# A change to a kernel

A Trainium2 kernel in raw Bass. Each change is traced through the code before it is run; then its result is given, and at the end why.

## The inputs

From the reference program:

~~~python
kernel_name = 'mk_conv_attn_hybrid_d2_conv_nhwc256_r2_bd814d'
~~~

The reference program's inputs, by name, type and shape:

~~~text
x: float32 [4, 32, 32, 128]
L0_conv_Wq: float32 [128, 128]
L0_conv_Wk: float32 [128, 128]
L0_conv_Wv: float32 [128, 128]
L0_conv_w_lr: float32 [128]
L0_conv_w_forget: float32 [128]
L0_conv_w_eta: float32 [128]
L0_conv_w1_0: float32 [128, 256]
L0_conv_w2_0: float32 [256, 128]
L0_conv_w1_1: float32 [128, 256]
L0_conv_w2_1: float32 [256, 128]
L1_attn_Wt: float32 [128, 32]
L1_attn_Wx: float32 [128, 32]
L1_attn_bh: float32 [32]
L1_attn_Wa: float32 [32, 1]
L1_attn_ba: float32 [1]
L1_ffn_Wr: float32 [128, 8]
L1_ffn_br: float32 [8]
L1_ffn_ln_g: float32 [8, 128]
L1_ffn_ln_b: float32 [8, 128]
L1_ffn_W1: float32 [8, 128, 512]
L1_ffn_b1: float32 [8, 512]
L1_ffn_W2: float32 [8, 512, 128]
L1_ffn_b2: float32 [8, 128]
~~~

## The kernel

This version passes the check below. Parts that the changes do not touch are left out, as marked.

~~~python
from contextlib import ExitStack
import concourse.bass as bass
from concourse import mybir
F32 = mybir.dt.float32
ALU = mybir.AluOpType
ACT = mybir.ActivationFunctionType
AX = mybir.AxisListType
B, T, C, D = 4, 32, 32, 128
S = T * C
NT = B * S // 128
DE = 256
NC_E = DE // 128
U = 32
WIN = 32
E = 8
H = 512
MAX_LR = 0.1
GELU_C = 0.7978845608028654
GELU_A = 0.044715
C_ID, C_MEAN, C_GRP, C_BAND, C_EDGE, C_RANK, C_SEL = 0, 128, 256, 384, 544, 800, 808
C_ALL = C_SEL + 512
PARAMS = ("21", "11", "10", "20")
def prepare(nc, st, sb, inp, consts):
    sem = lambda name: st.enter_context(nc.semaphore(name))
    NP = 3 * D + 3
    with ExitStack() as ctx:
        xs = ctx.enter_context(nc.sbuf_tensor("xs", [128, T, 128], F32))
        xf = ctx.enter_context(nc.sbuf_tensor("xf", [128, T, B, C], F32))
        xg = ctx.enter_context(nc.sbuf_tensor("xg", [128, T, B, C], F32))
        proj = ctx.enter_context(nc.sbuf_tensor("proj", [128, T, NP], F32))
        wcat = ctx.enter_context(nc.sbuf_tensor("wcat", [128, NP], F32))
        bst = ctx.enter_context(nc.sbuf_tensor("bst", [128, B, 2, 6], F32))
        mv = ctx.enter_context(nc.sbuf_tensor("mv", [128, B, 2], F32))
        me = ctx.enter_context(nc.sbuf_tensor("me", [128, B, 2], F32))
        ge = ctx.enter_context(nc.sbuf_tensor("ge", [128, B, 2], F32))
        gvar = ctx.enter_context(nc.sbuf_tensor("gvar", [128, B], F32))
        gsd = ctx.enter_context(nc.sbuf_tensor("gsd", [128, B], F32))
        grs = ctx.enter_context(nc.sbuf_tensor("grs", [128, B], F32))
        gneg = ctx.enter_context(nc.sbuf_tensor("gneg", [128, B], F32))
        ss = ctx.enter_context(nc.sbuf_tensor("ss", [128, T, 2], F32))
        sn = ctx.enter_context(nc.sbuf_tensor("sn", [128, T, 2], F32))
        sig = ctx.enter_context(nc.sbuf_tensor("sig", [128, 3, T], F32))
        ps = [ctx.enter_context(nc.psum_tensor(f"pp{i}", [128, 512], F32)) for i in range(8)]
        load_x, load_c, load_w, load_p = sem("load_x"), sem("load_c"), sem("load_w"), sem("load_p")
# ... lines 45 to 51 left out
        with nc.Block() as block:
            @block.sync
            def _(sp):
                xv = inp["x"].rearrange("b t c d -> b c t d")
                for b in range(B):
                    sp.dma_start(xs[32 * b:32 * b + 32, :, :], xv[b]).then_inc(load_x, 16)
                sp.dma_start(sb["cst"][:, :], consts).then_inc(load_c, 16)
                sp.dma_start(sb["x1"][:, :, :], inp["x"].rearrange("b t c d -> (b t c) d").rearrange("(n p) d -> p n d", p=128)).then_inc(sb["load_xb"], 16)
            @block.scalar
            def _(act):
                for a, k in ((0, "L0_conv_Wq"), (128, "L0_conv_Wk"), (256, "L0_conv_Wv")):
                    act.dma_start(wcat[:, a:a + 128], inp[k]).then_inc(load_w, 16)
                for i, k in enumerate(("L0_conv_w_lr", "L0_conv_w_forget", "L0_conv_w_eta")):
                    act.dma_start(wcat[:, 384 + i:385 + i], inp[k].rearrange("(d a) -> d a", a=1)).then_inc(load_w, 16)
                for k, src in (("10", "L0_conv_w1_0"), ("11", "L0_conv_w1_1")):
                    act.dma_start(sb["first" + k][:, :], inp[src]).then_inc(load_p, 16)
                for k, src in (("20", "L0_conv_w2_0"), ("21", "L0_conv_w2_1")):
                    act.dma_start(sb["first" + k][:, :].rearrange("p (h d) -> p h d", h=2),
                                  inp[src].rearrange("(h p) d -> p h d", p=128)).then_inc(load_p, 16)
                for g in range(T // 4):
                    act.wait_ge(xt_done, g + 1)
                    nc.scalar.copy(xf[:, 4 * g:4 * g + 4, :, :].rearrange("p t b c -> p (t b c)"), ps[g % 4][:, :]).then_inc(xf_ready, 1)
                act.wait_ge(gn_chain, 5)
                nc.scalar.activation(gsd[:, :], gvar[:, :], ACT.Sqrt).then_inc(gn_sqrt, 1)
                for t in range(T):
                    act.wait_ge(proj_done, t + 1)
                    nc.scalar.copy(proj[:, t, :], ps[t % 4][:, 0:NP]).then_inc(proj_ready, 1)
                act.wait_ge(proj_ready, T)
                nc.scalar.activation(xs[:, :, :], proj[:, :, 0:128], ACT.Square).then_inc(sq_ready, 1)
                act.wait_ge(xg_ready, B)
                nc.scalar.activation(xf[:, :, :, :].rearrange("p t b c -> p t (b c)"), proj[:, :, 128:256], ACT.Square).then_inc(sq_ready, 1)
                act.wait_ge(nrm_chain, 1)
                nc.scalar.activation(sn[:, :, :], ss[:, :, :], ACT.Sqrt).then_inc(nrm_sqrt, 1)
                nc.scalar.activation(sig[:, :, :], proj[:, :, 384:387].rearrange("p t g -> p g t"), ACT.Sigmoid).then_inc(sig_ready, 1)
                for g in range(T // 4):
                    act.wait_ge(qk_turned, 2 * g + 2)
                    nc.scalar.copy(sb["kf"][:, 4 * g:4 * g + 4, :].rearrange("p t n -> p (t n)"), ps[4 + g % 2][:, :]).then_inc(qk_ready, 1)
                act.wait_ge(load_p, 16 * 4)
            @block.tensor
            def _(pe):
                cst = sb["cst"]
                ident = cst[:, C_ID:C_ID + 128]
                pe.wait_ge(load_c, 16)
                pe.wait_ge(load_x, 64)
                for t in range(T):
                    if t % 4 == 0 and t >= 16:
                        pe.wait_ge(xf_ready, t // 4 - 3)
                    i = nc.tensor.transpose(ps[(t // 4) % 4][:, 128 * (t % 4):128 * (t % 4) + 128], xs[:, t, :], ident)
                    if t % 4 == 3:
                        i.then_inc(xt_done, 1)
                pe.wait_ge(gn_chain, 3)
                pe.wait_ge(xf_ready, T // 4)
                nc.tensor.matmul(ps[7][:, 0:2 * B], cst[:, C_GRP:C_GRP + 128],
                                 me[:, :, :].rearrange("p b s -> p (b s)"), start=True, stop=True).then_inc(gn_sum, 1)
                pe.wait_ge(xg_ready, B)
                pe.wait_ge(load_w, 16 * 6)
                for t in range(T):
                    if t >= 4:
                        pe.wait_ge(proj_ready, t - 3)
                    nc.tensor.matmul(ps[t % 4][:, 0:NP], xg[:, t, :, :].rearrange("p b c -> p (b c)"), wcat[:, :],
                                     start=True, stop=True).then_inc(proj_done, 1)
                pe.wait_ge(sig_ready, 1)
                for b in range(B):
                    nc.tensor.matmul(ps[6][:, 64 * b:64 * b + 64], cst[:, C_SEL + 128 * b:C_SEL + 128 * b + 128],
                                     sig[:, 1:3, :].rearrange("p g t -> p (g t)"), start=True, stop=True)
                nc.tensor.matmul(ps[6][:, 256:256 + T], cst[:, C_MEAN:C_MEAN + 128], sig[:, 0, :],
                                 start=True, stop=True).then_inc(gate_done, 1)
                pe.wait_ge(qk_normed, 1)
                for g in range(T // 4):
                    if g >= 2:
                        pe.wait_ge(qk_ready, g - 1)
                    for j in range(2):
                        if g >= 2:
                            pe.wait_ge(q_copied, g - 1)
                        for i in range(4):
                            t = 4 * g + i
                            src = proj[:, t, 0:128] if j == 0 else sb["ktok"][:, t, :]
                            m = nc.tensor.transpose(ps[(0 if j == 0 else 4) + g % 2][:, 128 * i:128 * i + 128], src, ident)
                        m.then_inc(qk_turned, 1)
            @block.vector
            def _(dve):
# ... lines 133 to 170 left out
                dve.wait_ge(nrm_sqrt, 1)
                nc.vector.tensor_scalar(sn[:, :, :], sn[:, :, :], 1e-12, None, ALU.max).then_inc(nrm_chain, 1)
                dve.wait_ge(nrm_chain, 2)
                nc.vector.reciprocal(sn[:, :, :], sn[:, :, :]).then_inc(nrm_chain, 1)
# ... lines 175 to 180 left out
                for b in range(B):
                    nc.vector.tensor_copy(sb["coef"][:, :, b], gates[:, b, 1, :])
                    nc.vector.tensor_scalar(sb["coef"][:, :, 4 + b], gates[:, b, 0, :], -1.0, 1.0, ALU.mult, ALU.add)
                nc.vector.tensor_scalar(sb["coef"][:, :, 8], ps[6][:, 256:256 + T], -MAX_LR * 2.0 / (C * D), None, ALU.mult).then_inc(coef_ready, 1)
                dve.wait_ge(coef_ready, 1)
                nc.vector.tensor_tensor(sb["vs"][:, :, :], proj[:, :, 256:384], sb["coef"][:, :, 8:9].to_broadcast([128, T, 128]), ALU.mult)
# ... lines 187 to 190 left out
def learn(nc, st, sb):
    sem = lambda name: st.enter_context(nc.semaphore(name))
    with ExitStack() as ctx:
        def buf(name, shape):
            return ctx.enter_context(nc.sbuf_tensor("l_" + name, shape, F32))
        W = {k: sb["w" + k] for k in PARAMS}
        M = {k: buf("m" + k, [128, B, 256]) for k in PARAMS}
        WT = {k: buf("wt" + k, [128, B, 256]) for k in ("21", "11", "20")}
        Q = {k: buf("q" + k, [128, B, 256]) for k in ("21", "11", "20")}
# ... lines 200 to 208 left out
        def bank(name, n=1):
            return ctx.enter_context(nc.psum_tensor("lp_" + name, [128, 512 * n], F32))
        ps_a, ps_b, ps_h, ps_t = bank("a"), bank("b"), bank("h"), bank("t")
# ... lines 212 to 224 left out
        w_ready = {k: sem("l_w" + k) for k in PARAMS}
# ... lines 226 to 231 left out
        def grad_bank(b):
            return ps_g[b // 2][:, 512 * (b % 2):512 * (b % 2) + 256]
        def rows(b):
            return slice(32 * b, 32 * b + 32)
        def step_of(t, k):
            return sb[k][:, bass.ds(t, 1), :].rearrange("p a n -> p (a n)")
        with nc.Block() as block:
            @block.gpsimd
            def _(pool):
                def update(t, k, n, q):
                    for h in range(2):
                        pool.wait_ge(mom_ready, t * 16 + 16 + 4 * (n - 1) + 2 * h + 2)
                        pool.wait_ge(kept, t * 3 + q)
                        b = slice(2 * h, 2 * h + 2)
                        nc.gpsimd.tensor_tensor(W[k][:, b, :], Q[k][:, b, :], M[k][:, b, :], ALU.add).then_inc(w_ready[k], 1)
                nc.gpsimd.tensor_copy(kt[:, :], sb["kf"][:, 0, :]).then_inc(kt_in, 1)
                with pool.Fori(0, T) as t:
                    pool.wait_ge(mm_done, t * 7 + A0)
                    nc.gpsimd.tensor_copy(kt[:, :], sb["kf"][:, bass.ds(t + 1, 1), :].rearrange("p a n -> p (a n)")).then_inc(kt_in, 1)
                    update(t, "21", G21, 1)
                    update(t, "11", G11, 2)
                    update(t, "20", G20, 3)
# ... lines 254 to 479 left out
def read_out(nc, st, sb, inp):
    sem = lambda name: st.enter_context(nc.semaphore(name))
    with ExitStack() as ctx:
        def buf(name, shape):
            return ctx.enter_context(nc.sbuf_tensor("r_" + name, shape, F32))
# ... lines 485 to 489 left out
        ps_a0, ps_a1 = (ctx.enter_context(nc.psum_tensor("rp_a" + n, [128, 1024], F32)) for n in "01")
        ps_h, ps_z, ps_x = (ctx.enter_context(nc.psum_tensor("rp_" + n, [128, 512], F32)) for n in "hzx")
# ... lines 492 to 494 left out
        a0_done, h_done, a1_done, z_done, x_done = (sem("r_" + n) for n in ("a0", "h", "a1", "z", "x"))
        g0_ready, g1_ready, h_ready, z_ready = (sem("r_" + n) for n in ("g0r", "g1r", "hr", "zr"))
        x1_ready, st_ready, mv_ready = sem("r_x1"), sem("r_st"), sem("r_mv")
        N = B * S // 512
        order = ("10", "20", "11", "21")
        def q(n):
            return sb["qf"][:, n // 2, 16 * (n % 2):16 * (n % 2) + 16, :].rearrange("p t c -> p (t c)")
        with nc.Block() as block:
            @block.scalar
            def _(act):
                for k in range(N + 2):
                    if k < N:
                        act.wait_ge(a0_done, k + 1)
                        if k >= 2:
                            act.wait_ge(h_done, k - 1)
                        nc.scalar.activation(g0[k % 2][:, :], ps_a0[:, :], ACT.Gelu_apprx_tanh).then_inc(g0_ready, 1)
                    if k >= 2:
                        n = k - 2
                        act.wait_ge(a1_done, n + 1)
                        if n >= 2:
                            act.wait_ge(z_done, n - 1)
                        nc.scalar.activation(g1[n % 2][:, :], ps_a1[:, :], ACT.Gelu_apprx_tanh).then_inc(g1_ready, 1)
            @block.tensor
            def _(pe):
                ident = sb["cst"][:, C_ID:C_ID + 128]
                for i, k, p in ((2, "20", ps_z), (4, "21", ps_x)):
                    pe.wait_ge(wf_ready, i)
                    for h in range(2):
                        m = nc.tensor.transpose(p[:, 128 * h:128 * h + 128], wm[k][:, 128 * h:128 * h + 128], ident)
                    m.then_inc(wm_turned, 1)
                for k in range(N + 4):
                    if k < N:
                        pe.wait_ge(wf_ready, 1)
                        if k >= 1:
                            pe.wait_ge(g0_ready, k)
                        for h in range(2):
                            i = nc.tensor.matmul(ps_a0[:, 512 * h:512 * h + 512], wf["10"][:, 128 * h:128 * h + 128], q(k),
                                                 start=True, stop=True)
                        i.then_inc(a0_done, 1)
                    if 1 <= k <= N:
                        n = k - 1
                        pe.wait_ge(wt_copied, 1)
                        pe.wait_ge(g0_ready, n + 1)
                        if n >= 1:
                            pe.wait_ge(h_ready, n)
                        for h in range(2):
                            i = nc.tensor.matmul(ps_h[:, :], wf["20"][:, 128 * h:128 * h + 128], g0[n % 2][:, 512 * h:512 * h + 512],
                                                 start=h == 0, stop=h == 1)
                        i.then_inc(h_done, 1)
                    if 2 <= k <= N + 1:
                        n = k - 2
                        pe.wait_ge(wf_ready, 3)
                        pe.wait_ge(h_ready, n + 1)
                        if n >= 1:
                            pe.wait_ge(g1_ready, n)
                        for h in range(2):
                            i = nc.tensor.matmul(ps_a1[:, 512 * h:512 * h + 512], wf["11"][:, 128 * h:128 * h + 128], h1[n % 4][:, :],
                                                 start=True, stop=True)
                        i.then_inc(a1_done, 1)
                    if 3 <= k <= N + 2:
                        n = k - 3
                        pe.wait_ge(wt_copied, 2)
                        pe.wait_ge(g1_ready, n + 1)
                        if n >= 1:
                            pe.wait_ge(z_ready, n)
                        for h in range(2):
                            i = nc.tensor.matmul(ps_z[:, :], wf["21"][:, 128 * h:128 * h + 128], g1[n % 2][:, 512 * h:512 * h + 512],
                                                 start=h == 0, stop=h == 1)
                        i.then_inc(z_done, 1)
                    if 4 <= k:
                        n = k - 4
                        pe.wait_ge(z_ready, n + 1)
                        if n >= 1:
                            pe.wait_ge(x1_ready, n)
                        for i in range(4):
                            m = nc.tensor.transpose(ps_x[:, 128 * i:128 * i + 128], z[n % 2][:, 128 * i:128 * i + 128], ident)
                        m.then_inc(x_done, 1)
            @block.vector
            def _(dve):
                for i, k in enumerate(order):
                    w = wm.get(k, wf[k])
                    nc.vector.tensor_reduce(w[:, :], sb["w" + k][:, :, :].rearrange("p b n -> p n b"), AX.X, ALU.add).then_inc(wf_sum, 1)
                    dve.wait_ge(wf_sum, i + 1)
                    nc.vector.tensor_scalar(w[:, :], w[:, :], 1.0 / B, None, ALU.mult).then_inc(wf_ready, 1)
                    if k in wm:
                        dve.wait_ge(wm_turned, 1 if k == "20" else 2)
                        nc.vector.tensor_copy(wf[k][:, :], ps_z[:, 0:256] if k == "20" else ps_x[:, 0:256]).then_inc(wt_copied, 1)
                for k in range(1, N + 5):
                    if k <= N:
                        n = k - 1
                        dve.wait_ge(h_done, n + 1)
                        if n >= 4:
                            dve.wait_ge(a1_done, n - 3)
                            dve.wait_ge(z_ready, n - 3)
                        nc.vector.tensor_tensor(h1[n % 4][:, :], ps_h[:, :], q(n), ALU.add).then_inc(h_ready, 1)
                    if 3 <= k <= N + 2:
                        n = k - 3
                        dve.wait_ge(z_done, n + 1)
                        dve.wait_ge(h_ready, n + 1)
                        if n >= 2:
                            dve.wait_ge(x_done, n - 1)
                        nc.vector.tensor_tensor(z[n % 2][:, :], ps_z[:, :], h1[n % 4][:, :], ALU.add).then_inc(z_ready, 1)
                    if 4 <= k <= N + 3:
                        n = k - 4
                        dve.wait_ge(x_done, n + 1)
                        dve.wait_ge(sb["load_xb"], 16)
                        x1 = sb["x1"][:, 4 * n:4 * n + 4, :].rearrange("p t f -> p (t f)")
                        nc.vector.tensor_tensor(x1, ps_x[:, :], x1, ALU.add).then_inc(x1_ready, 1)
                    if 5 <= k:
                        n = k - 5
                        dve.wait_ge(x1_ready, n + 1)
                        for i in range(4):
                            m = nc.vector.bn_stats(bst[:, 4 * n + i, :], sb["x1"][:, 4 * n + i, :])
                        m.then_inc(st_ready, 1)
                        dve.wait_ge(st_ready, n + 1)
                        for i in range(4):
                            m = nc.vector.bn_aggr(sb["mv"][:, 4 * n + i, :], bst[:, 4 * n + i, :])
                        m.then_inc(mv_ready, 1)
def attend(nc, st, sb, inp):
    sem = lambda name: st.enter_context(nc.semaphore(name))
    HALF = WIN // 2
    QL, QN = WIN - 1, (WIN - 1) + S + WIN
    R = 6
    SPAN = S + WIN
    NTB = S // 128
    with ExitStack() as ctx:
        def buf(name, shape):
            return ctx.enter_context(nc.sbuf_tensor("t_" + name, shape, F32))
# ... lines 623 to 628 left out
        hs = [buf(f"h{i}", [128, SPAN]) for i in range(R)]
# ... lines 630 to 636 left out
        ps = [ctx.enter_context(nc.psum_tensor(f"tp{i}", [128, 512], F32)) for i in range(6)]
        ps_e = ctx.enter_context(nc.psum_tensor("tp_e", [128, 1024], F32))
# ... lines 639 to 651 left out
        def on_pool(j):
            return j % 3 == 2
        def nth(j):
            return sum(on_pool(i) == on_pool(j) for i in range(j + 1))
# ... lines 656 to 664 left out
        with nc.Block() as block:
            @block.sync
            def _(sp):
                sp.dma_start(wt[:, :], inp["L1_attn_Wt"]).then_inc(load, 16)
                sp.dma_start(wx[:, :], inp["L1_attn_Wx"]).then_inc(load, 16)
                for b in range(B):
                    sp.dma_start(bh[32 * b:32 * b + 32, :], inp["L1_attn_bh"].rearrange("(u a) -> u a", a=1)).then_inc(load, 16)
                sp.dma_start(ba[:, :], inp["L1_attn_ba"].partition_broadcast(128)).then_inc(load, 16)
                sp.wait_ge(wa_clear, 1)
                for b in range(B):
                    sp.dma_start(wa[32 * b:32 * b + 32, b:b + 1], inp["L1_attn_Wa"]).then_inc(load_wa, 16)
                sp.wait_ge(cleared, 2)
                for b in range(B):
                    sp.wait_ge(xl_ready, 8 * b + 8)
                    sp.dma_start(xsh[HALF:128, b, 0:NTB, :], xl[0:128 - HALF, 8 * b:8 * b + 8, :]).then_inc(shifted, 16)
                    sp.dma_start(xsh[0:HALF, b, 1:NTB + 1, :], xl[128 - HALF:128, 8 * b:8 * b + 8, :]).then_inc(shifted, 16)
            @block.gpsimd
            def _(pool):
                nc.gpsimd.memset(wa[:, :], 0.0).then_inc(wa_clear, 1)
                nc.gpsimd.memset(xsh[:, :, 0, :], 0.0).then_inc(cleared, 1)
                nc.gpsimd.memset(xsh[:, :, NTB, :], 0.0).then_inc(cleared, 1)
                nc.gpsimd.memset(qp[:, :], 0.0).then_inc(cleared, 1)
                nc.gpsimd.memset(kp[:, :], 0.0).then_inc(cleared, 1)
                pool.wait_ge(qk_ready, 2)
                for j in range(WIN):
                    if on_pool(j):
                        add(nc.gpsimd, pool, j)
            @block.scalar
            def _(act):
                act.wait_ge(ve, 1)
                nc.scalar.activation(std[:, :], std[:, :], ACT.Sqrt).then_inc(std_ready, 1)
                for g in range(NT // 4):
                    act.wait_ge(xl_turned, g + 1)
                    nc.scalar.copy(xlf[:, 512 * g:512 * g + 512], ps[g % 2][:, :]).then_inc(xlf_ready, 1)
                act.wait_ge(cleared, 4)
                act.wait_ge(load, 16 * 7)
                for h in range(2):
                    act.wait_ge(qk_done, 2 * h + 1)
                    nc.scalar.activation(qp[:, QL + 512 * h:QL + 512 * h + 512], ps[2 + h][:, :], ACT.Identity, bias=bh[:, 0:1])
                    act.wait_ge(qk_done, 2 * h + 2)
                    nc.scalar.copy(kp[:, HALF + 512 * h:HALF + 512 * h + 512], ps[4 + h][:, :]).then_inc(qk_ready, 1)
                for j in range(WIN):
                    act.wait_ge(sum_ready[on_pool(j)], nth(j))
                    t0 = -starts(j)[1]
                    nc.scalar.activation(hs[j % R][:, t0:t0 + S], hs[j % R][:, t0:t0 + S], ACT.Tanh).then_inc(tanh_ready, 1)
                act.wait_ge(soft, 3)
                nc.scalar.activation(e[:, :, :, :], e[:, :, :, :], ACT.Exp).then_inc(exp_ready, 1)
                for n in range(NTB):
                    act.wait_ge(at_done, n + 1)
                    if n >= 2:
                        act.wait_ge(v_done, n - 1)
                    nc.scalar.copy(at1[n % 2][:, :], ps[n % 2][:, :])
                    nc.scalar.copy(at2[n % 2][:, :], ps[2 + n % 2][0:32, :]).then_inc(at_ready, 1)
            @block.tensor
            def _(pe):
                ident = sb["cst"][:, C_ID:C_ID + 128]
                for g in range(NT // 4):
                    pe.wait_ge(xl_ready, 4 * g + 4)
                    if g >= 2:
                        pe.wait_ge(xlf_ready, g - 1)
                    for i in range(4):
                        m = nc.tensor.transpose(ps[g % 2][:, 128 * i:128 * i + 128], xl[:, 4 * g + i, :], ident)
                    m.then_inc(xl_turned, 1)
                pe.wait_ge(load, 16 * 7)
                pe.wait_ge(xlf_ready, NT // 4)
                for h in range(2):
                    for w, o in ((wt, 2), (wx, 4)):
                        for b in range(B):
                            m = nc.tensor.matmul(ps[o + h][32 * b:32 * b + 32, :], w[:, :], xlf[:, 1024 * b + 512 * h:1024 * b + 512 * h + 512],
                                                 start=True, stop=True)
                        m.then_inc(qk_done, 1)
                pe.wait_ge(load_wa, 16 * B)
                for j in range(WIN):
                    pe.wait_ge(tanh_ready, j + 1)
                    t0 = -starts(j)[1]
                    jj = (j + HALF) % WIN
                    for n in range(NTB):
                        m = nc.tensor.matmul(ps_e[:, 128 * n + jj:128 * n + jj + 3 * WIN + 1:WIN], hs[j % R][:, t0 + 128 * n:t0 + 128 * n + 128],
                                             wa[:, :], start=True, stop=True)
                    m.then_inc(e_done, 1)
                pe.wait_ge(shifted, 16 * 2 * B)
                pe.wait_ge(qk_ready, 2)
                for k in range(NTB + 1):
                    if k < NTB:
                        n = k
                        pe.wait_ge(am_ready, n + 1)
                        if n >= 2:
                            pe.wait_ge(at_ready, n - 1)
                        for b in range(B):
                            nc.tensor.transpose(ps[n % 2][:, 128 * b:128 * b + 128], am[n % 2][:, b, 0:128], ident)
                        for b in range(B):
                            m = nc.tensor.transpose(ps[2 + n % 2][0:32, 128 * b:128 * b + 128], am[n % 2][:, b, 128:160], ident)
                        m.then_inc(at_done, 1)
                    if k >= 1:
                        n = k - 1
                        pe.wait_ge(at_ready, n + 1)
                        if n >= 2:
                            pe.wait_ge(x2_ready, n - 1)
                        for b in range(B):
                            nc.tensor.matmul(ps[4 + n % 2][:, 128 * b:128 * b + 128], at1[n % 2][:, 128 * b:128 * b + 128],
                                             xsh[:, b, n, :], start=True, stop=False)
                            m = nc.tensor.matmul(ps[4 + n % 2][:, 128 * b:128 * b + 128], at2[n % 2][:, 128 * b:128 * b + 128],
                                                 xsh[0:32, b, n + 1, :], start=False, stop=True)
                        m.then_inc(v_done, 1)
            @block.vector
            def _(dve):
                mv = sb["mv"]
                nc.vector.tensor_scalar(std[:, :], mv[:, :, 1], 1e-5, None, ALU.add).then_inc(ve, 1)
                dve.wait_ge(std_ready, 1)
                nc.vector.reciprocal(rstd[:, :], std[:, :]).then_inc(rstd_ready, 1)
                dve.wait_ge(rstd_ready, 1)
                for n in range(NT):
                    nc.vector.tensor_scalar(xl[:, n, :], sb["x1"][:, n, :], mv[:, n, 0:1], rstd[:, n:n + 1],
                                            ALU.subtract, ALU.mult).then_inc(xl_ready, 1)
                dve.wait_ge(qk_ready, 2)
                for j in range(WIN):
                    if not on_pool(j):
                        add(nc.vector, dve, j)
                dve.wait_ge(e_done, WIN)
                edge = sb["cst"][:, C_EDGE:C_EDGE + NTB * WIN].rearrange("p (n j) -> p n j", j=WIN)
                pe_ = ps_e[:, :].rearrange("p (n b j) -> p n b j", n=NTB, b=B)
                for b in range(B):
                    m = nc.vector.scalar_tensor_tensor(out=e[:, :, b, :], in0=pe_[:, :, b, :], scalar=ba[:, 0:1], in1=edge,
                                                       op0=ALU.add, op1=ALU.add)
                m.then_inc(soft, 1)
                dve.wait_ge(soft, 1)
                er = e[:, :, :, :].rearrange("p n b j -> p (n b) j")
                bc = mx[:, :].rearrange("p (n a) -> p n a", a=1).to_broadcast([128, NTB * B, WIN])
                nc.vector.tensor_reduce(mx[:, :], er, AX.X, ALU.max).then_inc(soft, 1)
                dve.wait_ge(soft, 2)
                nc.vector.tensor_tensor(er, er, bc, ALU.subtract).then_inc(soft, 1)
                dve.wait_ge(exp_ready, 1)
                nc.vector.tensor_reduce(mx[:, :], er, AX.X, ALU.add).then_inc(soft, 1)
                dve.wait_ge(soft, 4)
                nc.vector.reciprocal(mx[:, :], mx[:, :]).then_inc(soft, 1)
                dve.wait_ge(soft, 5)
                nc.vector.tensor_tensor(er, er, bc, ALU.mult).then_inc(soft, 1)
                dve.wait_ge(soft, 6)
                band = sb["cst"][:, C_BAND:C_BAND + 160].rearrange("p (r j) -> p r j", j=WIN)
                x1v = sb["x1"][:, :, :].rearrange("p (b n) f -> p b n f", b=B)
                for k in range(NTB + 2):
                    if k < NTB:
                        if k >= 2:
                            dve.wait_ge(at_done, k - 1)
                        for b in range(B):
                            m = nc.vector.tensor_tensor(am[k % 2][:, b, :].rearrange("p (r j) -> p r j", j=WIN),
                                                        e[:, k, b:b + 1, :].to_broadcast([128, 5, WIN]), band, ALU.mult)
                        m.then_inc(am_ready, 1)
                    if k >= 2:
                        n = k - 2
                        dve.wait_ge(v_done, n + 1)
                        nc.vector.tensor_tensor(x1v[:, :, n, :], ps[4 + n % 2][:, :].rearrange("p (b f) -> p b f", b=B),
                                                x1v[:, :, n, :], ALU.add).then_inc(x2_ready, 1)
                dve.wait_ge(x2_ready, NTB)
                for n in range(NT):
                    m = nc.vector.bn_stats(bst[:, n, :], sb["x1"][:, n, :])
                m.then_inc(st_ready, 1)
                dve.wait_ge(st_ready, 1)
                for n in range(NT):
                    m = nc.vector.bn_aggr(mv[:, n, :], bst[:, n, :])
                m.then_inc(mv_ready, 1)
def experts(nc, st, sb, inp, out):
    sem = lambda name: st.enter_context(nc.semaphore(name))
    NH = H // 128
    with ExitStack() as ctx:
        def buf(name, shape):
            return ctx.enter_context(nc.sbuf_tensor("f_" + name, shape, F32))
        std, r1, v2, s2, r12 = (buf(n, [128, NT]) for n in ("std", "r1", "v2", "s2", "r12"))
        xn = buf("xn", [128, 4, 128])
        xnf = buf("xnf", [128, NT * 128])
        wr, br = buf("wr", [128, E]), buf("br", [128, E])
        lg, key, sel, ex, lg2 = (buf(n, [128, NT, E]) for n in ("lg", "key", "sel", "ex", "lg2"))
        m1, mk = buf("m1", [128, NT]), buf("mk", [128, NT])
        wt8 = buf("wt8", [E, NT * 128])
        b2 = buf("b2", [E, 128])
        NROW = 2 * E + E * NH
        rowp, colp = buf("rowp", [NROW, 128]), buf("colp", [128, NROW])
        lng, lnb, b1t = colp[:, 0:E], colp[:, E:2 * E], colp[:, 2 * E:NROW].rearrange("p (e h) -> p e h", h=NH)
        w1 = [buf(f"w1{i}", [128, H]) for i in range(2)]
        w1g = [buf(f"w1g{i}", [128, H]) for i in range(2)]
        w2 = [buf(f"w2{i}", [128, NH, 128]) for i in range(2)]
        hb = [buf(f"hb{i}", [128, NH]) for i in range(2)]
        hh = [buf(f"hh{i}", [128, NH, 512]) for i in range(2)]
        ps_h = [ctx.enter_context(nc.psum_tensor(f"fp_h{i}", [128, 512], F32)) for i in range(4)]
        ps_y = [ctx.enter_context(nc.psum_tensor(f"fp_y{i}", [128, 512], F32)) for i in range(2)]
        ps_r, ps_b = (ctx.enter_context(nc.psum_tensor("fp_" + n, [128, 512], F32)) for n in "rb")
        load, load_w, stored = sem("f_load"), [sem("f_lw0"), sem("f_lw1")], sem("f_out")
        nrm, sq1 = sem("f_nrm"), sem("f_sq")
        xn_ready, xn_turned, xnf_ready = sem("f_xn"), sem("f_turn"), sem("f_xnf")
        lg_done, rt, ex_ready = sem("f_lg"), sem("f_rt"), sem("f_ex")
        wt_done, wt_ready, bt_done, bt_used = sem("f_wt"), sem("f_wtr"), sem("f_bt"), sem("f_btu")
        w_ready, hb_done, hb_ready = sem("f_w"), sem("f_hbd"), sem("f_hb")
        h_done, h_ready, y_done, y_used = sem("f_h"), sem("f_hr"), sem("f_y"), sem("f_yu")
        col_done, col_ready = sem("f_cold"), sem("f_col")
        NCH = S * B // 512
        NN = E * NCH
        with nc.Block() as block:
            @block.sync
            def _(sp):
                sp.dma_start(wr[:, :], inp["L1_ffn_Wr"]).then_inc(load, 16)
                sp.dma_start(br[:, :], inp["L1_ffn_br"].partition_broadcast(128)).then_inc(load, 16)
                sp.dma_start(b2[:, :], inp["L1_ffn_b2"]).then_inc(load, 16)
                sp.dma_start(rowp[0:E, :], inp["L1_ffn_ln_g"]).then_inc(load, 16)
                sp.dma_start(rowp[E:2 * E, :], inp["L1_ffn_ln_b"]).then_inc(load, 16)
                sp.dma_start(rowp[2 * E:NROW, :], inp["L1_ffn_b1"].rearrange("e (h p) -> (e h) p", p=128)).then_inc(load, 16)
                for e in range(E):
                    if e >= 2:
                        sp.wait_ge(y_done, NCH * (e - 1))
                    sp.dma_start(w1[e % 2][:, :], inp["L1_ffn_W1"][e]).then_inc(load_w[e % 2], 16)
                    sp.dma_start(w2[e % 2][:, :, :], inp["L1_ffn_W2"][e].rearrange("(h p) d -> p h d", p=128)).then_inc(load_w[e % 2], 16)
                ov = out.rearrange("b t c d -> (b t c) d").rearrange("(n p) d -> p n d", p=128)
                for n in range(NCH):
                    sp.wait_ge(y_used, 4 * (NN - NCH + n + 1))
                    sp.dma_start(ov[:, 4 * n:4 * n + 4, :], sb["x1"][:, 4 * n:4 * n + 4, :]).then_inc(stored, 16)
                sp.wait_ge(stored, 16 * NCH)
            @block.scalar
            def _(act):
                act.wait_ge(nrm, 1)
                nc.scalar.activation(std[:, :], std[:, :], ACT.Sqrt).then_inc(sq1, 1)
                act.wait_ge(nrm, 5)
                nc.scalar.activation(s2[:, :], v2[:, :], ACT.Sqrt).then_inc(sq1, 1)
                for g in range(NT // 4):
                    act.wait_ge(xn_turned, g + 1)
                    nc.scalar.copy(xnf[:, 512 * g:512 * g + 512], ps_y[g % 2][:, :]).then_inc(xnf_ready, 1)
                act.wait_ge(rt, 12)
                nc.scalar.activation(ex[:, :, :], ex[:, :, :], ACT.Exp).then_inc(ex_ready, 1)
                for g in range(NT // 4):
                    act.wait_ge(wt_done, g + 1)
                    nc.scalar.copy(wt8[:, 512 * g:512 * g + 512], ps_y[g % 2][0:E, :]).then_inc(wt_ready, 1)
                for n in range(NN):
                    e = n // NCH
                    act.wait_ge(hb_ready, e + 1)
                    if n >= 2:
                        act.wait_ge(y_done, n - 1)
                    for h in range(NH):
                        act.wait_ge(h_done, NH * n + h + 1)
                        nc.scalar.activation(hh[n % 2][:, h, :], ps_h[h][:, :], ACT.Gelu, bias=hb[e % 2][:, h:h + 1]).then_inc(h_ready, 1)
            @block.tensor
            def _(pe):
                ident = sb["cst"][:, C_ID:C_ID + 128]
                pe.wait_ge(load, 96)
                nc.tensor.transpose(ps_b[:, 0:NROW], rowp[:, :], ident[0:NROW, 0:NROW]).then_inc(col_done, 1)
                for g in range(NT // 4):
                    if g >= 2:
                        pe.wait_ge(xnf_ready, g - 1)
                    for i in range(4):
                        pe.wait_ge(xn_ready, 4 * g + i + 1)
                        m = nc.tensor.transpose(ps_y[g % 2][:, 128 * i:128 * i + 128], xn[:, i, :], ident)
                        m.then_inc(sb["xn_used"], 1) if i < 3 else m.then_inc(xn_turned, 1)
                pe.wait_ge(xnf_ready, NT // 4)
                pe.wait_ge(load, 96)
                for n in range(NT):
                    m = nc.tensor.matmul(ps_r[:, E * n:E * n + E], xnf[:, 128 * n:128 * n + 128], wr[:, :], start=True, stop=True)
                m.then_inc(lg_done, 1)
                pe.wait_ge(rt, 16)
                for g in range(NT // 4):
                    if g >= 2:
                        pe.wait_ge(wt_ready, g - 1)
                    for i in range(4):
                        m = nc.tensor.transpose(ps_y[g % 2][0:E, 128 * i:128 * i + 128], sel[:, 4 * g + i, :], ident)
                    m.then_inc(wt_done, 1)
                for g in range(NT // 4):
                    pe.wait_ge(wt_ready, g + 1)
                    if g >= 1:
                        pe.wait_ge(bt_used, g)
                    for i in range(4):
                        n = 4 * g + i
                        m = nc.tensor.matmul(ps_b[:, 128 * i:128 * i + 128], wt8[:, 128 * n:128 * n + 128], b2[:, :], start=True, stop=True)
                    m.then_inc(bt_done, 1)
                pe.wait_ge(bt_used, NT // 4)
                for k in range(NN + 1):
                    if k < NN:
                        n, e = k, k // NCH
                        pe.wait_ge(w_ready, e + 1)
                        if n % NCH == 0:
                            pe.wait_ge(col_ready, 1)
                            for h in range(NH):
                                m = nc.tensor.matmul(ps_r[:, h:h + 1], w1[e % 2][:, 128 * h:128 * h + 128], lnb[:, e:e + 1], start=True, stop=True)
                            m.then_inc(hb_done, 1)
                        for h in range(NH):
                            if n >= 1:
                                pe.wait_ge(h_ready, NH * (n - 1) + h + 1)
                            nc.tensor.matmul(ps_h[h][:, :], w1g[e % 2][:, 128 * h:128 * h + 128],
                                             xnf[:, 512 * (n % NCH):512 * (n % NCH) + 512], start=True, stop=True).then_inc(h_done, 1)
                    if k >= 1:
                        n, e = k - 1, (k - 1) // NCH
                        pe.wait_ge(h_ready, NH * (n + 1))
                        if n >= 2:
                            pe.wait_ge(y_used, 4 * (n - 1))
                        for i in range(4):
                            for h in range(NH):
                                m = nc.tensor.matmul(ps_y[n % 2][:, 128 * i:128 * i + 128], hh[n % 2][:, h, 128 * i:128 * i + 128],
                                                     w2[e % 2][:, h, :], start=h == 0, stop=h == NH - 1)
                        m.then_inc(y_done, 1)
            @block.vector
            def _(dve):
                mv = sb["mv"]
                nc.vector.tensor_scalar(std[:, :], mv[:, :, 1], 1e-5, None, ALU.add).then_inc(nrm, 1)
                dve.wait_ge(sq1, 1)
                nc.vector.reciprocal(r1[:, :], std[:, :]).then_inc(nrm, 1)
# ... lines 965 to 968 left out
                dve.wait_ge(nrm, 4)
                nc.vector.tensor_scalar(v2[:, :], v2[:, :], 1e-5, None, ALU.add).then_inc(nrm, 1)
                dve.wait_ge(sq1, 2)
                nc.vector.reciprocal(r12[:, :], s2[:, :]).then_inc(nrm, 1)
# ... lines 973 to 975 left out
                for n in range(NT):
                    if n >= 4:
                        g, i = (n - 4) // 4, (n - 4) % 4
                        if i < 3:
                            dve.wait_ge(sb["xn_used"], 3 * g + i + 1)
                        else:
                            dve.wait_ge(xn_turned, g + 1)
                    nc.vector.tensor_scalar(xn[:, n % 4, :], sb["x1"][:, n, :], mv[:, n, 0:1], r12[:, n:n + 1],
                                            ALU.subtract, ALU.mult).then_inc(xn_ready, 1)
                dve.wait_ge(col_done, 1)
                nc.vector.tensor_copy(colp[:, :], ps_b[:, 0:NROW]).then_inc(col_ready, 1)
                dve.wait_ge(col_ready, 1)
                step = [0]
                def link(i):
                    step[0] += 1
                    i.then_inc(rt, 1)
                    dve.wait_ge(rt, step[0])
                def per_tile(v):
                    return v.rearrange("p (n a) -> p n a", a=1).to_broadcast([128, NT, E])
                def per_expert(v):
                    return v.rearrange("p (a e) -> p a e", a=1).to_broadcast([128, NT, E])
# ... lines 997 to 1025 left out
                for g in range(NT // 4):
                    dve.wait_ge(bt_done, g + 1)
                    x = sb["x1"][:, 4 * g:4 * g + 4, :].rearrange("p n f -> p (n f)")
                    nc.vector.tensor_tensor(x, ps_b[:, :], x, ALU.add).then_inc(bt_used, 1)
                def prepare_w(e):
                    if e >= 2:
                        dve.wait_ge(y_done, NCH * (e - 1))
                    dve.wait_ge(load_w[e % 2], 32 * (e // 2 + 1))
                    nc.vector.tensor_scalar(w1g[e % 2][:, :], w1[e % 2][:, :], lng[:, e:e + 1], None, ALU.mult).then_inc(w_ready, 1)
                def prepare_b(e):
                    dve.wait_ge(hb_done, e + 1)
                    nc.vector.tensor_tensor(hb[e % 2][:, :], ps_r[:, 0:NH], b1t[:, e, :], ALU.add).then_inc(hb_ready, 1)
                prepare_w(0)
                prepare_b(0)
                for n in range(NN):
                    e = n // NCH
                    if n % NCH == 1 and e + 1 < E:
                        prepare_w(e + 1)
                    dve.wait_ge(y_done, n + 1)
                    if n >= NCH:
                        dve.wait_ge(y_used, 4 * (n - NCH + 1))
                    for i in range(4):
                        j = 4 * (n % NCH) + i
                        nc.vector.scalar_tensor_tensor(out=sb["x1"][:, j, :], in0=ps_y[n % 2][:, 128 * i:128 * i + 128],
                                                       scalar=sel[:, j, e:e + 1], in1=sb["x1"][:, j, :],
                                                       op0=ALU.mult, op1=ALU.add).then_inc(y_used, 1)
                    if n % NCH == NCH - 1 and e + 1 < E:
                        prepare_b(e + 1)
def build(nc, inp, consts, out, stop=None, dbg=None):
    with ExitStack() as st:
        sb = {}
        def alloc(name, shape, dt=F32, stack=st):
            sb[name] = stack.enter_context(nc.sbuf_tensor("s_" + name, shape, dt))
        alloc("cst", [128, C_ALL])
        alloc("x1", [128, NT, 128])
        alloc("mv", [128, NT, 2])
        sb["load_xb"] = st.enter_context(nc.semaphore("load_xb"))
# ... lines 1063 to 1090 left out
        sb["xn_used"] = st.enter_context(nc.semaphore("f_xnu"))
        sb["f_w2"] = st.enter_context(nc.semaphore("f_wsum"))
        experts(nc, st, sb, inp, out)
_INS = ['x', 'L0_conv_Wq', 'L0_conv_Wk', 'L0_conv_Wv', 'L0_conv_w_lr', 'L0_conv_w_forget', 'L0_conv_w_eta',
# ... lines 1095 to 1114 left out
def kernel(**inputs):
# ... lines 1116 to 1121 left out
    for name in _INS:
        a = _np.ascontiguousarray(inputs[name])
        arrays[f"in_{name}_dram"] = a
        aps[name] = nc.dram_tensor(f"in_{name}_dram", a.shape, _mybir.dt.from_np(a.dtype), kind="ExternalInput").ap()
    c = shape_constants()
    arrays["in_constants_dram"] = c
    consts = nc.dram_tensor("in_constants_dram", c.shape, _mybir.dt.float32, kind="ExternalInput").ap()
    out = nc.dram_tensor("out_0_dram", (B, T, C, D), _mybir.dt.float32, kind="ExternalOutput").ap()
# ... lines 1130 to 1133 left out
~~~

## The check

Each version is built for the chip and then run in the instruction-level simulator with its race detector on. The run must end, and the outputs must be finite and agree with the reference within bounds. A version can fail by a data race, a semaphore race, a deadlock, NaN or inf, wrong values, a read of memory that it has not written, or a refusal by the build. The simulator fills memory that was never written with NaN and refuses most reads of bytes that still belong to an earlier tile.

## Change 1, to the kernel above

~~~diff
--- before.py
+++ after.py
@@ -2,6 +2,7 @@
 import concourse.bass as bass
 from concourse import mybir
 F32 = mybir.dt.float32
+BF16 = mybir.dt.bfloat16
 ALU = mybir.AluOpType
 ACT = mybir.ActivationFunctionType
 AX = mybir.AxisListType
@@ -827,8 +828,10 @@
     sem = lambda name: st.enter_context(nc.semaphore(name))
     NH = H // 128
     with ExitStack() as ctx:
-        def buf(name, shape):
-            return ctx.enter_context(nc.sbuf_tensor("f_" + name, shape, F32))
+        def buf(name, shape, dt=F32):
+            return ctx.enter_context(nc.sbuf_tensor("f_" + name, shape, dt))
+        def split(name, shape):
+            return [buf(name + part, shape, BF16) for part in ("_hi", "_lo")]
         std, r1, v2, s2, r12 = (buf(n, [128, NT]) for n in ("std", "r1", "v2", "s2", "r12"))
         xn = buf("xn", [128, 4, 128])
         xnf = buf("xnf", [128, NT * 128])
@@ -842,12 +845,17 @@
         lng, lnb, b1t = colp[:, 0:E], colp[:, E:2 * E], colp[:, 2 * E:NROW].rearrange("p (e h) -> p e h", h=NH)
         w1 = [buf(f"w1{i}", [128, H]) for i in range(2)]
         w1g = [buf(f"w1g{i}", [128, H]) for i in range(2)]
+        w1s, w2s = [split(f"w1s{i}", [128, H]) for i in range(2)], [split(f"w2s{i}", [128, NH, 128]) for i in range(2)]
+        xs = split("xs", [128, NT * 128])
+        hs = [split(f"hs{i}", [128, NH, 512]) for i in range(2)]
         w2 = [buf(f"w2{i}", [128, NH, 128]) for i in range(2)]
         hb = [buf(f"hb{i}", [128, NH]) for i in range(2)]
         hh = [buf(f"hh{i}", [128, NH, 512]) for i in range(2)]
+        PRODUCTS = ((0, 0), (0, 1), (1, 0))
         ps_h = [ctx.enter_context(nc.psum_tensor(f"fp_h{i}", [128, 512], F32)) for i in range(4)]
         ps_y = [ctx.enter_context(nc.psum_tensor(f"fp_y{i}", [128, 512], F32)) for i in range(2)]
         ps_r, ps_b = (ctx.enter_context(nc.psum_tensor("fp_" + n, [128, 512], F32)) for n in "rb")
+        x_hi, x_lo, w_hi, w_lo, h_hi, h_lo = (sem("f_" + n) for n in ("xhi", "xlo", "whi", "wlo", "hhi", "hlo"))
         load, load_w, stored = sem("f_load"), [sem("f_lw0"), sem("f_lw1")], sem("f_out")
         nrm, sq1 = sem("f_nrm"), sem("f_sq")
         xn_ready, xn_turned, xnf_ready = sem("f_xn"), sem("f_turn"), sem("f_xnf")
@@ -869,7 +877,8 @@
                 sp.dma_start(rowp[2 * E:NROW, :], inp["L1_ffn_b1"].rearrange("e (h p) -> (e h) p", p=128)).then_inc(load, 16)
                 for e in range(E):
                     if e >= 2:
-                        sp.wait_ge(y_done, NCH * (e - 1))
+                        sp.wait_ge(w_lo, 2 * (e - 1))
+                        sp.wait_ge(hb_done, e - 1)
                     sp.dma_start(w1[e % 2][:, :], inp["L1_ffn_W1"][e]).then_inc(load_w[e % 2], 16)
                     sp.dma_start(w2[e % 2][:, :, :], inp["L1_ffn_W2"][e].rearrange("(h p) d -> p h d", p=128)).then_inc(load_w[e % 2], 16)
                 ov = out.rearrange("b t c d -> (b t c) d").rearrange("(n p) d -> p n d", p=128)
@@ -886,6 +895,8 @@
                 for g in range(NT // 4):
                     act.wait_ge(xn_turned, g + 1)
                     nc.scalar.copy(xnf[:, 512 * g:512 * g + 512], ps_y[g % 2][:, :]).then_inc(xnf_ready, 1)
+                    act.wait_ge(xnf_ready, g + 1)
+                    nc.scalar.copy(xs[0][:, 512 * g:512 * g + 512], xnf[:, 512 * g:512 * g + 512]).then_inc(x_hi, 1)
                 act.wait_ge(rt, 12)
                 nc.scalar.activation(ex[:, :, :], ex[:, :, :], ACT.Exp).then_inc(ex_ready, 1)
                 for g in range(NT // 4):
@@ -895,10 +906,28 @@
                     e = n // NCH
                     act.wait_ge(hb_ready, e + 1)
                     if n >= 2:
-                        act.wait_ge(y_done, n - 1)
+                        act.wait_ge(h_lo, 2 * (n - 1))
                     for h in range(NH):
                         act.wait_ge(h_done, NH * n + h + 1)
                         nc.scalar.activation(hh[n % 2][:, h, :], ps_h[h][:, :], ACT.Gelu, bias=hb[e % 2][:, h:h + 1]).then_inc(h_ready, 1)
+                    if n >= 2:
+                        act.wait_ge(y_done, n - 1)
+                    for a in range(2):
+                        act.wait_ge(h_ready, NH * n + 2 * a + 2)
+                        nc.scalar.copy(hs[n % 2][0][:, 2 * a:2 * a + 2, :], hh[n % 2][:, 2 * a:2 * a + 2, :]).then_inc(h_hi, 1)
+            @block.gpsimd
+            def _(pool):
+                for e in range(E):
+                    pool.wait_ge(w_ready, e + 1)
+                    pool.wait_ge(load_w[e % 2], 32 * (e // 2 + 1))
+                    if e >= 2:
+                        pool.wait_ge(y_done, NCH * (e - 1))
+                    for i, (w, ws) in enumerate(((w1g, w1s), (w2, w2s))):
+                        w, (hi, lo) = w[e % 2], ws[e % 2]
+                        w, hi, lo = (x[(slice(None),) * (2 + i)] for x in (w, hi, lo))
+                        nc.gpsimd.tensor_copy(hi, w).then_inc(w_hi, 1)
+                        pool.wait_ge(w_hi, 2 * e + i + 1)
+                        nc.gpsimd.tensor_tensor(lo, w, hi, ALU.subtract).then_inc(w_lo, 1)
             @block.tensor
             def _(pe):
                 ident = sb["cst"][:, C_ID:C_ID + 128]
@@ -935,26 +964,35 @@
                 for k in range(NN + 1):
                     if k < NN:
                         n, e = k, k // NCH
-                        pe.wait_ge(w_ready, e + 1)
                         if n % NCH == 0:
+                            pe.wait_ge(load_w[e % 2], 32 * (e // 2 + 1))
                             pe.wait_ge(col_ready, 1)
+                            if e >= 1:
+                                pe.wait_ge(hb_ready, e)
                             for h in range(NH):
                                 m = nc.tensor.matmul(ps_r[:, h:h + 1], w1[e % 2][:, 128 * h:128 * h + 128], lnb[:, e:e + 1], start=True, stop=True)
                             m.then_inc(hb_done, 1)
+                            pe.wait_ge(w_lo, 2 * e + 1)
+                        if e == 0:
+                            pe.wait_ge(x_lo, n + 1)
                         for h in range(NH):
                             if n >= 1:
                                 pe.wait_ge(h_ready, NH * (n - 1) + h + 1)
-                            nc.tensor.matmul(ps_h[h][:, :], w1g[e % 2][:, 128 * h:128 * h + 128],
-                                             xnf[:, 512 * (n % NCH):512 * (n % NCH) + 512], start=True, stop=True).then_inc(h_done, 1)
+                            for i, (a, c) in enumerate(PRODUCTS):
+                                m = nc.tensor.matmul(ps_h[h][:, :], w1s[e % 2][a][:, 128 * h:128 * h + 128],
+                                                     xs[c][:, 512 * (n % NCH):512 * (n % NCH) + 512], start=i == 0, stop=i == 2)
+                            m.then_inc(h_done, 1)
                     if k >= 1:
                         n, e = k - 1, (k - 1) // NCH
-                        pe.wait_ge(h_ready, NH * (n + 1))
+                        pe.wait_ge(w_lo, 2 * e + 2)
+                        pe.wait_ge(h_lo, 2 * (n + 1))
                         if n >= 2:
                             pe.wait_ge(y_used, 4 * (n - 1))
                         for i in range(4):
                             for h in range(NH):
-                                m = nc.tensor.matmul(ps_y[n % 2][:, 128 * i:128 * i + 128], hh[n % 2][:, h, 128 * i:128 * i + 128],
-                                                     w2[e % 2][:, h, :], start=h == 0, stop=h == NH - 1)
+                                for j, (a, c) in enumerate(PRODUCTS):
+                                    m = nc.tensor.matmul(ps_y[n % 2][:, 128 * i:128 * i + 128], hs[n % 2][a][:, h, 128 * i:128 * i + 128],
+                                                         w2s[e % 2][c][:, h, :], start=(h, j) == (0, 0), stop=(h, j) == (NH - 1, 2))
                         m.then_inc(y_done, 1)
             @block.vector
             def _(dve):
@@ -982,6 +1020,10 @@
                             dve.wait_ge(xn_turned, g + 1)
                     nc.vector.tensor_scalar(xn[:, n % 4, :], sb["x1"][:, n, :], mv[:, n, 0:1], r12[:, n:n + 1],
                                             ALU.subtract, ALU.mult).then_inc(xn_ready, 1)
+                for g in range(NT // 4):
+                    dve.wait_ge(x_hi, g + 1)
+                    nc.vector.tensor_tensor(xs[1][:, 512 * g:512 * g + 512], xnf[:, 512 * g:512 * g + 512],
+                                            xs[0][:, 512 * g:512 * g + 512], ALU.subtract).then_inc(x_lo, 1)
                 dve.wait_ge(col_done, 1)
                 nc.vector.tensor_copy(colp[:, :], ps_b[:, 0:NROW]).then_inc(col_ready, 1)
                 dve.wait_ge(col_ready, 1)
@@ -1029,7 +1071,7 @@
                     nc.vector.tensor_tensor(x, ps_b[:, :], x, ALU.add).then_inc(bt_used, 1)
                 def prepare_w(e):
                     if e >= 2:
-                        dve.wait_ge(y_done, NCH * (e - 1))
+                        dve.wait_ge(w_lo, 2 * (e - 1))
                     dve.wait_ge(load_w[e % 2], 32 * (e // 2 + 1))
                     nc.vector.tensor_scalar(w1g[e % 2][:, :], w1[e % 2][:, :], lng[:, e:e + 1], None, ALU.mult).then_inc(w_ready, 1)
                 def prepare_b(e):
@@ -1037,7 +1079,17 @@
                     nc.vector.tensor_tensor(hb[e % 2][:, :], ps_r[:, 0:NH], b1t[:, e, :], ALU.add).then_inc(hb_ready, 1)
                 prepare_w(0)
                 prepare_b(0)
-                for n in range(NN):
+                for k in range(NN + 1):
+                    if k < NN:
+                        if k >= 2:
+                            dve.wait_ge(y_done, k - 1)
+                        for a in range(2):
+                            dve.wait_ge(h_hi, 2 * k + a + 1)
+                            nc.vector.tensor_tensor(hs[k % 2][1][:, 2 * a:2 * a + 2, :], hh[k % 2][:, 2 * a:2 * a + 2, :],
+                                                    hs[k % 2][0][:, 2 * a:2 * a + 2, :], ALU.subtract).then_inc(h_lo, 1)
+                    if k == 0:
+                        continue
+                    n = k - 1
                     e = n // NCH
                     if n % NCH == 1 and e + 1 < E:
                         prepare_w(e + 1)
~~~

### Trace

1. The hunks, in order.
 - `BF16` constant.
 - `buf` gains a dtype; `split` makes a hi/lo pair in bf16.
 - New SBUF `w1s`, `w2s`, `xs`, `hs`; `PRODUCTS`; six semaphores `x_hi, x_lo, w_hi, w_lo, h_hi, h_lo`.
 - Sync: reload of `w1`/`w2` is gated by `w_lo` and `hb_done` in place of `y_done`.
 - Scalar: writes `xs[0]`; `hh` reuse is gated by `h_lo`; writes `hs[..][0]`, incrementing `h_hi`.
 - New gpsimd block: splits `w1g` and `w2`.
 - Tensor: waits change; three bf16 products per fp32 product into `ps_h` and `ps_y`.
 - Vector: `xs[1]` loop; `prepare_w` gated by `w_lo`; main loop becomes `for k in range(NN + 1)`, with `hs[..][1]` written at the head and the old body run for `n = k - 1`.

2. Constants and space. B*S = 4096, so NCH = 8, NN = 64, NT = 32, NH = 4. Added per partition: `xs` 2 x 8 KiB, `hs` 4 x 4 KiB, `w1s` 4 x 1 KiB, `w2s` 4 x 1 KiB, so 40 KiB. Printed buffers of `experts` come to about 16 (`xnf`) + 16 (`wt8`) + 16 (`hh`) + 12 (weights) + about 12 KiB of small ones, with `x1` 16 KiB and `cst` about 5 KiB. The sum is well under the roughly 208 KiB usable, so space is no concern from what is printed.

3. Are the new operands legal? The gpsimd instructions touch only `w1g`, `w1s`, `w2`, `w2s`, all in SBUF. The slices `(slice(None),) * (2 + i)` give 2 dims for `w1g` and 3 for `w2`, which match the shapes. Matmul pairs are both bf16 with fp32 PSUM output: 512 columns into `ps_h[h]`, one bank. Legal.

4. Accumulation groups. For `ps_h[h]`, `start=i == 0` and `stop=i == 2` cover one group per bank. For `ps_y`, each column slice i starts at `(h, j) == (0, 0)` and finishes all 12 products before the next slice starts. The Trainium skill's PSUM page says a `first_mm` clears the bits of the whole bank, not the data; slice i-1 is already complete by then, so nothing is lost.

5. `xs`. Scalar copies `xnf` group g, after `act.wait_ge(xnf_ready, g + 1)`, and increments `x_hi`. Vector waits `x_hi >= g + 1`, subtracts, increments `x_lo` 1 to 8. PE waits `x_lo >= n + 1` for n = 0..7. Does vector block anything here? All 32 `xn` tiles are issued before this loop, and PE can turn them all without vector's later work. Scalar's first eight groups need only `xn_turned`. The loop ends.

6. Weights, expert 0. `prepare_w(0)` waits `load_w[0] >= 32`, sets `w_ready` = 1. Gpsimd then writes `w1s[0][0]`, waits `w_hi >= 1`, writes the lo part, `w_lo` = 1; then `w2`: `w_hi` 2, `w_lo` 2. PE at n = 0 waits `w_lo >= 1` before the first product and `w_lo >= 2` before the second layer. `prepare_b(0)` needs `hb_done >= 1`, which PE gives before its `w_lo` wait. No cycle at the start; `hb_ready` = 1.

7. Reloads, e = 2: sync waits `w_lo >= 2` and `hb_done >= 1`. The readers of `w1[0]` are the vector product (ahead of `w_ready`, hence of gpsimd's `w_lo`) and the hb matmuls; of `w2[0]`, gpsimd. Both waits cover them. For the last, e = 7: `w_lo >= 12`, experts 0..5. The rewrite of `w1g` in `prepare_w(2)` waits `w_lo >= 2`, and gpsimd is now its only reader. Gpsimd's rewrite of `w1s[0]` at e = 2 waits `y_done >= 8`, after all eight chunks of expert 0. Ordered.

8. `hh` and `hs`, early trips. Scalar n = 0: four Gelus, `h_ready` = 4; copies a = 0, 1 after `h_ready` 2 and 4, `h_hi` = 2. Vector k = 0: waits `h_hi` 1 and 2, `h_lo` = 2, then `continue`. PE at k = 1 waits `h_lo >= 2` for chunk 0 and gives `y_done` = 1. Scalar n = 2 waits `h_lo >= 2` for `hh[0]` and `y_done >= 1` for `hs[0][0]`; vector k = 2 waits `y_done >= 1` for `hs[0][1]`. Buffers are protected.

9. Vector's order across k against scalar's needs. At k = 1, vector waits `h_hi` 3 and 4 (chunk 1), then handles chunk n = 0 with `y_done >= 1`. At k = 2, after chunk 2's halves, n = 1 and `prepare_w(1)` runs: `w_ready` = 2, with `load_w[1]` loaded at the outset. Gpsimd then does expert 1, `w_lo` = 4. So far everything that vector waits for is available.

10. Is the expert boundary still satisfied, now that vector asks for chunk k before finishing chunk k - 1? Scalar begins chunk n with `act.wait_ge(hb_ready, e + 1)`. For n = 8, e = 1, so `hb_ready >= 2` is needed. The only increment is in `prepare_b`: `prepare_b(0)` gave 1, and `prepare_b(1)` is called under `if n % NCH == NCH - 1 and e + 1 < E`, that is at n = 7. With `n = k - 1`, that is the tail of iteration k = 8.

11. Iteration k = 8 on vector, by hand: `k < NN`; `dve.wait_ge(y_done, 7)` is met; then a = 0: `dve.wait_ge(h_hi, 2 * 8 + 0 + 1)` = 17. Scalar has added 2 per chunk for chunks 0..7, so `h_hi` = 16. The 17th comes only from scalar's chunk 8 copy, which follows its `hb_ready >= 2` wait. That increment stands later in vector's own stream, behind the wait for 17. Vector waits on scalar and scalar on vector.

12. Could another engine break it? PE at k = 8 sees `hb_ready >= 1`, `load_w[1]` and `w_lo >= 3`, runs the hb matmuls (`hb_done` = 2) and chunk 8's products, but neither raises `h_hi` nor `hb_ready`. It finishes chunk 7 (`y_done` = 8), and at k = 9 stalls on `h_ready >= 33`. Gpsimd touches neither semaphore. The in-order streams of vector and scalar leave no way round, and no left-out line lies in this loop.

13. Remaining place: `ps_r` columns 0:4 for e = 1 are rewritten after `pe.wait_ge(hb_ready, e)`, so vector's read for expert 0 is done. Closed.

14. Weighing. Buffers, banks and semaphore counts hold through chunk 7. The one fault is certain on every schedule: at k = 8 vector waits `h_hi >= 17` while scalar waits `hb_ready >= 2`. Nothing earlier traced as a race or refusal. The forecast is a deadlock at the first expert change.

Verdict before the run: it deadlocks (chance of passing: 2 in 100).

### Result

The version deadlocked.

~~~text
DeadlockException: Deadlock detected!
simulate(): machine quiescent with 36 timeline(s) still parked — deadlock:
  core 0 I-2508: parked on SemWait { wait: SyncWait { sync_type: semaphore, id: 202, ant_name: Some("f_wlo"), wait_mode: sem_ge_imm, wait_value: Some(6), wait_reg: None }, receive_overhead_ns: 0 }
  core 0 I-2714: parked on SemWait { wait: SyncWait { sync_type: semaphore, id: 223, ant_name: Some("f_hb"), wait_mode: sem_ge_imm, wait_value: Some(2), wait_reg: None }, receive_overhead_ns: 4 }
  core 0 I-3572: parked on SemWait { wait: SyncWait { sync_type: semaphore, id: 221, ant_name: Some("f_w"), wait_mode: sem_ge_imm, wait_value: Some(3), wait_reg: None }, receive_overhead_ns: 8 }
  core 0 I-4389: parked on SemWait { wait: SyncWait { sync_type: semaphore, id: 225, ant_name: Some("f_hr"), wait_mode: sem_ge_imm, wait_value: Some(33), wait_reg: None }, receive_overhead_ns: 29 }
  core 0 I-8404: parked on SemWait { wait: SyncWait { sync_type: semaphor
~~~

## Trying a fix

Steps 10 and 11 found this fault. The message shows scalar parked on `f_hb` at 2, PE on `f_hr` at 33, gpsimd on `f_w` at 3 and sync on `f_wlo` at 6; it is cut before any line for vector's wait for `h_hi` 17.

~~~diff
--- before.py
+++ after.py
@@ -1082,4 +1082,6 @@
                 for k in range(NN + 1):
                     if k < NN:
+                        if k > 0 and k % NCH == 0:
+                            prepare_b(k // NCH)
                         if k >= 2:
                             dve.wait_ge(y_done, k - 1)
@@ -1102,6 +1104,4 @@
                                                        scalar=sel[:, j, e:e + 1], in1=sb["x1"][:, j, :],
                                                        op0=ALU.mult, op1=ALU.add).then_inc(y_used, 1)
-                    if n % NCH == NCH - 1 and e + 1 < E:
-                        prepare_b(e + 1)
 def build(nc, inp, consts, out, stop=None, dbg=None):
     with ExitStack() as st:
~~~

`prepare_b(1)` now runs at k = 8 before the wait for `h_hi` 17. It needs `hb_done` 2, which PE gives after chunk 6's second layer and before `w_lo` 3; nothing there needs vector's tail for chunk 7. Overwriting `hb[e % 2]` is safe, since the `h_hi` waits at k - 1 follow every Gelu of the older expert. Calls stay seven after `prepare_b(0)`. The remaining risk is a later race or wrong value that the deadlock hid. Chance of passing: 90 in 100.

The patched version passed the check.

The run confirms that the wait cycle is gone and that no race or wrong value lay behind it in the simulator; the patched version was not run on a chip. The patch cures the fault. The split products stay, but vector's accumulation of chunk 7 now stands behind the wait for `hb_done` 2. By the code, a call at the end of the tail for chunk 6, at k = 7, would give vector the same stream of instructions.

## Why change 1 failed

The rule is from the code: each engine's stream runs in order, and a wait cannot be met by an increment behind it. Before the change, vector asked nothing of a chunk until it had finished the one before: its loop waited for `y_done` of chunk n, and `prepare_b(e + 1)` came ahead of any wait on chunk n + 1.

A chip would likely hang too (not run): the Trainium skill's page on debugging hangs lists an unsatisfiable set of semaphore waits as a usual cause.

The trace in hindsight. The forecast before the first run was right, and steps 10 and 11 decided it. Step 12's stall, `h_ready >= 33`, is the printed `f_hr` value. Step 5 is false in one phrase: "Scalar's first eight groups need only `xn_turned`"; each also passes `act.wait_ge(xnf_ready, g + 1)`, met by scalar's own copy, so its conclusion stands. Step 2 also puts the small buffers at about 12 KiB; the printed shapes come to about 9 KiB, and its conclusion stands. The space sum in step 2 rested partly on unseen allocations; the run got as far as the expert loop, so the build accepted it. The patched version passed, so the simulator has no objection to the buffer orders of steps 7 and 8.

To carry over. When a loop is shifted so that an engine asks for chunk k before finishing chunk k - 1, check each increment left in the loop's tail: at group boundaries the producer of chunk k may be waiting for exactly that increment.
